# A change to a kernel

A Trainium2 kernel in raw Bass. Each change is traced through the code before it is run; then its result is given, and at the end why.

## The inputs

From the reference program:

~~~python
kernel_name = 'mk_adaln_d2_jaxref_r8_e86b7f'
~~~

The reference program's inputs, by name, type and shape:

~~~text
L0_attn_x: float32 [8, 1024, 128]
L0_attn_Wq: float32 [512, 128]
L0_attn_Wk: float32 [512, 128]
L0_attn_Wv: float32 [1024, 128]
L0_ffn_w_q: float32 [128, 2048]
L0_ffn_bn_gamma: float32 [2048]
L0_ffn_bn_beta: float32 [2048]
L0_ffn_keys: float32 [8, 32, 2, 128]
L0_ffn_down_embed: float32 [1024, 128]
L0_ffn_up_embed: float32 [1024, 128]
L0_c: float32 [8, 128]
L0_wmod: float32 [128, 768]
L1_attn_W_qkva: float32 [384, 128]
L1_attn_gamma: float32 [128]
L1_ffn_W_r: float32 [128, 128]
L1_ffn_W_k: float32 [128, 128]
L1_ffn_W_v: float32 [128, 128]
L1_ffn_mu_r: float32 [128]
L1_ffn_mu_k: float32 [128]
L1_c: float32 [8, 128]
L1_wmod: float32 [128, 768]
~~~

## The kernel

This version passes the check below. Parts that the changes do not touch are left out, as marked.

~~~python
from contextlib import ExitStack
import concourse.bass as bass
from concourse import mybir
P = 128
B, N, D = 8, 1024, 128
TB = N // P
TT = B * TB
H, R = 8, 64
G = 16
NK, TOPK = 32, 8
STEPS_LOOP = 79
LN_EPS, BN_EPS, NORM_EPS = 1e-5, 1e-5, 1e-12
HALF = N // 2
ALU = mybir.AluOpType
ACT = mybir.ActivationFunctionType
AX = mybir.AxisListType
F32 = mybir.dt.float32
F32R = mybir.dt.float32r
BF16 = mybir.dt.bfloat16
U32 = mybir.dt.uint32
def spread(ap, axis, count):
    ap = ap.unsqueeze(axis)
    shape = list(ap.shape)
    shape[axis] = count
    return ap.broadcast_to(shape)
class Chain:
    def __init__(self, eng, sem, base):
        self.eng, self.sem, self.base, self.n = eng, sem, base, 0
    def __call__(self, instruction):
        self.n += 1
        instruction.then_inc(self.sem, 1)
        self.eng.wait_ge(self.sem, self.base + self.n)
# ... lines 33 to 45 left out
def build_modulation(nc, tag, cT, wmod, mod, last_gate, ones, banks):
    with ExitStack() as ctx:
        c_sb = ctx.enter_context(nc.sbuf_tensor(f"c_sb{tag}", [P, B], F32))
        w_sb = ctx.enter_context(nc.sbuf_tensor(f"wmod_sb{tag}", [P, 6 * D], F32))
        e_sb = ctx.enter_context(nc.sbuf_tensor(f"e_sb{tag}", [P, 3, B], F32))
        scb = ctx.enter_context(nc.sbuf_tensor(f"scb{tag}", [P, B, P], F32))
        tmp = ctx.enter_context(nc.sbuf_tensor(f"gate_tmp{tag}", [P, 2, B, D], F32))
        loaded = ctx.enter_context(nc.semaphore(f"mod_loaded{tag}"))
        exp_done = ctx.enter_context(nc.semaphore(f"mod_exp{tag}"))
        silu_ready = ctx.enter_context(nc.semaphore(f"mod_silu{tag}"))
        bank_full = ctx.enter_context(nc.semaphore(f"mod_full{tag}"))
        bank_free = ctx.enter_context(nc.semaphore(f"mod_free{tag}"))
        steps = ctx.enter_context(nc.semaphore(f"mod_steps{tag}"))
        block = ctx.enter_context(nc.Block())
        @block.sync
        def _(sp):
            sp.dma_start(c_sb[:], cT).then_inc(loaded, 16)
            sp.dma_start(w_sb[:], wmod).then_inc(loaded, 16)
        @block.scalar
        def _(act):
            act.wait_ge(loaded, 32)
            nc.scalar.activation(e_sb[:, 0, :], c_sb[:], ACT.Exp, scale=-1.0).then_inc(exp_done, 1)
        @block.tensor
        def _(pe):
            pe.wait_ge(loaded, 32)
            pe.wait_ge(silu_ready, 1)
            for b in range(B):
                if b >= 2:
                    pe.wait_ge(bank_free, b - 1)
                for k in range(2):
                    mm = nc.tensor.matmul(banks[b % 2][:, k * 512:k * 512 + 384], scb[:, b, :],
                                          w_sb[:, k * 384:(k + 1) * 384], start=True, stop=True)
                mm.then_inc(bank_full, 1)
        @block.vector
        def _(dve):
            link = Chain(dve, steps, 0)
            if ones is not None:
                link(nc.vector.memset(ones[:], 1.0))
            dve.wait_ge(exp_done, 1)
            link(nc.vector.tensor_scalar(e_sb[:, 1, :], e_sb[:, 0, :], 1.0, None, ALU.add))
            link(nc.vector.reciprocal(e_sb[:, 2, :], e_sb[:, 1, :]))
            link(nc.vector.tensor_tensor(e_sb[:, 1, :], e_sb[:, 2, :], c_sb[:], ALU.mult))
            nc.vector.tensor_copy(scb[:], spread(e_sb[:, 1, :], 2, P)).then_inc(silu_ready, 1)
            for b in range(B):
                dve.wait_ge(bank_full, b + 1)
                chunks = [banks[b % 2][:, k * 512:k * 512 + 384].rearrange("p (j d) -> p j d", j=3) for k in range(2)]
                nc.vector.tensor_copy(mod[:, 0:3, b, :], chunks[0]).then_inc(steps, 1)
                nc.vector.tensor_copy(mod[:, 3:5, b, :], chunks[1][:, 0:2]).then_inc(steps, 1)
                link.n += 2
                nc.vector.tensor_copy(last_gate[:, b, :], chunks[1][:, 2]).then_inc(bank_free, 1)
            dve.wait_ge(bank_free, B)
            dve.wait_ge(steps, link.n)
            for j in (1, 4):
                link(nc.vector.tensor_scalar(mod[:, j], mod[:, j], 1.0, None, ALU.add))
            for g in (mod[:, 2], last_gate[:]):
                link(nc.vector.tensor_scalar(tmp[:, 0], g, 0.0, 2.0, ALU.is_ge, ALU.mult))
                link(nc.vector.scalar_tensor_tensor(tmp[:, 1], g, -1.0, g, ALU.mult, ALU.max))
                link(nc.vector.tensor_scalar(tmp[:, 1], tmp[:, 1], 0.25, None, ALU.max))
                link(nc.vector.scalar_tensor_tensor(g, tmp[:, 0], -1.0, tmp[:, 1], ALU.add, ALU.mult))
def build_attention(nc, x_dram, w_qk, wv, xt, mod, ident, ident_dram, half_neg, bank2, ring, obank, x_scratch):
    with ExitStack() as ctx:
        def sb(name, shape, dt=F32):
            return ctx.enter_context(nc.sbuf_tensor(name, shape, dt))
        def sem(name):
            return ctx.enter_context(nc.semaphore(name))
# ... lines 111 to 154 left out
        def iteration_uses(b, h):
            g, last = b * H + h, b == B - 1
            found = []
            if not (last and h == H - 1):
                found += [("a", g + 1, i, k) for i in range(TB) for k in range(2)]
                found += [("v", g + 1, k) for k in range(2)] + [("r", g + 1)]
            if h == H - 2 and not last:
                found += [("t", b + 1, k) for k in range(2)]
            if not (last and h >= H - 2):
                found += [("p", g + 2, k) for k in range(2)]
            return found
# ... lines 166 to 174 left out
        def located(b, kind, ahead, *rest):
            b1 = b if isinstance(b, int) else 1
            return place[(kind, (b1 + ahead if kind == "t" else b1 * H + ahead), *rest)]
        def shift(b, value, per):
            return value if isinstance(b, int) else (b - 1) * per + value
        def bank_of(at):
            return at % 2
        def filled(b, at):
            return shift(b, at // 2 + 1, per_batch // 2)
# ... lines 184 to 194 left out
        def batches(eng, body):
            body(0, True, False)
            with eng.Fori(1, B - 1) as b:
                body(b, False, False)
            body(B - 1, False, True)
        def product_at(s):
            if s >= 10:
                return 0, 0, s - 10
            return (1, 1, s - 2) if s >= 2 else (1, 0, s + 6)
        block = ctx.enter_context(nc.Block())
        @block.sync
        def _(sp):
            sp.dma_start(xt[:, 0:TB, :], x_dram[:, 0:TB, :]).then_inc(x_loaded, 16)
            sp.dma_start(w_qk_sb[:], w_qk).then_inc(w_loaded, 16)
            sp.dma_start(ident[:], ident_dram).then_inc(w_loaded, 16)
            sp.dma_start(wv_sb[:], wv).then_inc(w_loaded, 16)
            for b in range(1, B):
                sp.dma_start(xt[:, b * TB:(b + 1) * TB, :], x_dram[:, b * TB:(b + 1) * TB, :]).then_inc(x_loaded, 16)
            def max_row(g, h):
                sp.wait_ge(neg_ready, g + 2)
                for i in range(TB):
                    sp.dma_start(q_lm[h % 2][R:R + 1, i * P:(i + 1) * P].bitcast(F32), neg_max[i:i + 1, :].bitcast(F32)).then_inc(row_ready, 16)
            def body(b, first, last):
                for h in range(H):
                    if h == 1 and not first:
                        sp.wait_ge(x_ready, b)
                        sp.dma_start(x_scratch[:, bass.ds((b - 1) * TB, TB), :], xt[:, bass.ds((b - 1) * TB, TB), :]).then_inc(x_stored, 16)
                    if not (last and h == H - 1):
                        max_row(b * H + h + 1, h + 1)
            max_row(0, 0)
            batches(sp, body)
            sp.wait_ge(x_ready, B)
            sp.dma_start(x_scratch[:, (B - 1) * TB:, :], xt[:, (B - 1) * TB:, :]).then_inc(x_stored, 16)
        @block.gpsimd
        def _(pool):
            for s in primed:
                nc.gpsimd.sem_inc(s, 1)
            pool.wait_ge(consts, 5)
            def rstd(n):
                pool.wait_ge(var_ready, n)
                nc.gpsimd.tensor_tensor(stats[:, 3, :], stats[:, 2, :], half_neg[:, 0:TB], ALU.pow).then_inc(rstd_ready, 1)
            def second_k(g, h):
                pool.wait_ge(hi_ready, 6 * g + 6)
                if not (isinstance(g, int) and g < 2):
                    pool.wait_ge(st_full[3], 4 * (g - 1))
                nc.gpsimd.sem_inc(turns, 1)
                nc.gpsimd.tensor_copy(k_h1[h % 2][0:R, :], k_hl[h % 2][0:R, :].bitcast(F32)).then_inc(k2_ready, 1)
            def body(b, first, last):
                for h in range(H):
                    g = b * H + h
                    for s in range(2 * TB):
                        if s == 4 and not (last and h == H - 1):
                            second_k(g + 1, h + 1)
                        if not first and h == 2 and s == 1:
                            rstd(2 * b + 1)
                        if not last and h == 4 and s == 1:
                            rstd(2 * b + 2)
            rstd(1)
            second_k(0, 0)
            batches(pool, body)
            rstd(2 * B)
        @block.scalar
        def _(act):
            def wait_full(b, at):
                act.wait_ge(ring_full[bank_of(at)], filled(b, at))
            def turned_h(b, ahead):
                for k in range(2):
                    at = located(b, "t", ahead, k)
                    wait_full(b, at)
                    nc.scalar.activation(hT[:, k * HALF:(k + 1) * HALF], ring[bank_of(at)][:], ACT.Copy).then_inc(hT_ready, 1)
            def q_and_k(b, h):
                s = h % 2
                if not (isinstance(b, int) and b * H + h < 2):
                    act.wait_ge(st_full[3], 4 * (b * H + h - 1))
                for k in range(2):
                    cols = slice(k * HALF, (k + 1) * HALF)
                    at = located(b, "p", h, k)
                    wait_full(b, at)
                    bank = ring[bank_of(at)]
                    nc.scalar.activation(q_hh[s][0:R, cols], bank[0:R, :], ACT.Copy).then_inc(hi_ready, 1)
                    nc.scalar.activation(k_hl[s][0:R, cols], bank[R:P, :], ACT.Copy).then_inc(hi_ready, 1)
                    nc.scalar.activation(q_hh[s][R:P, cols], bank[0:R, :], ACT.Copy).then_inc(hi_ready, 1)
            def v_out(b, h):
                g = b * H + h
                if not (isinstance(b, int) and g < 2):
                    act.wait_ge(o_full[1], 4 * (g - 1))
                for k in range(2):
                    at = located(b, "v", h, k)
                    wait_full(b, at)
                    nc.scalar.activation(v_one[h % 2][:, 4 * k:4 * k + 4, 0:D], ring[bank_of(at)][:].rearrange("p (m d) -> p m d", m=4), ACT.Copy).then_inc(v_ready, 1)
            def negated_max(b, h):
                at = located(b, "r", h)
                wait_full(b, at)
                act.wait_ge(row_ready, (b * H + h) * 16 * TB + 1)
                nc.scalar.activation(neg_max[:], ring[bank_of(at)][0:TB, 0:P], ACT.Copy, scale=-1.0).then_inc(neg_ready, 1)
            def exponentials(b, h, s):
                g, half, i = b * H + h, s // TB, s % TB
                if i == 0 and not (isinstance(b, int) and g == 0):
                    act.wait_ge(o_full[1], 2 * (2 * g + half) - 2)
                act.wait_ge(st_full[s % 4], 4 * g + s // 4 + 1)
                nc.scalar.activation(probs[:, half, i, :], st[s % 4], ACT.Exp).then_inc(st_free[s % 4], 1)
            def body(b, first, last):
                for h in range(H):
                    more = not (last and h == H - 1)
                    for s in range(2 * TB):
                        exponentials(b, h, s)
                        if s == 12 and more:
                            v_out(b, h + 1)
                        if s == 13 and more:
                            negated_max(b, h + 1)
                        if s == 14 and h == H - 2 and not last:
                            turned_h(b, 1)
                    if not (last and h >= H - 2):
                        q_and_k(b, h + 2)
            act.wait_ge(consts, 5)
            turned_h(0, 0)
            q_and_k(0, 0)
            v_out(0, 0)
            negated_max(0, 0)
            q_and_k(0, 1)
            batches(act, body)
# ... lines 316 to 323 left out
            def wait_full(b, at):
                dve.wait_ge(ring_full[bank_of(at)], filled(b, at))
# ... lines 326 to 348 left out
            def tiles_of(b):
                return xt[:, bass.ds(b * TB, TB), :] if not isinstance(b, int) else xt[:, b * TB:(b + 1) * TB, :]
            def row(j, b):
                return spread(mod[:, j, bass.ds(b, 1), :].rearrange("p o d -> p (o d)"), 1, TB)
            def first_norm(link, n, b, count):
                norm_step(link, n, tiles_of(b), h_tok[:], row(1, b), row(0, b), count, h_ready)
            def second_norm(link, n, b, count):
                norm_step(link, n, tiles_of(b), tiles_of(b), row(4, b), row(3, b), count, h2_ready, (x_stored, 16 * b + 16))
            def q_and_k(b, h):
                s, g = h % 2, b * H + h
                if not (isinstance(b, int) and g < 2):
                    dve.wait_ge(st_full[3], 4 * (g - 1))
                for k in range(2):
                    cols = slice(k * HALF, (k + 1) * HALF)
                    bank = ring[bank_of(located(b, "p", h, k))]
                    dve.wait_ge(hi_ready, 6 * g + 3 * k + 3)
                    nc.vector.tensor_tensor(q_lm[s][0:R, cols], bank[0:R, :], q_hh[s][0:R, cols].bitcast(F32), ALU.subtract).then_inc(lo_ready, 1)
                    nc.vector.tensor_tensor(k_hl[s][R:P, cols], bank[R:P, :], k_hl[s][0:R, cols].bitcast(F32), ALU.subtract).then_inc(lo_ready, 1)
            def row_maxima(b, h, i):
                if i == 0 and not (isinstance(b, int) and b * H + h == 0):
                    dve.wait_ge(max_ready, b * H + h)
                for k in range(2):
                    at = located(b, "a", h, i, k)
                    wait_full(b, at)
                    nc.vector.tensor_reduce(maxes[:, i, k:k + 1], ring[bank_of(at)][:], AX.X, ALU.max).then_inc(rows_maxed, 1)
            def whole_max(b, h):
                g = b * H + h
                dve.wait_ge(rows_maxed, (g + 1) * 2 * TB + 1)
                if not (isinstance(b, int) and g == 0):
                    dve.wait_ge(neg_ready, g + 1)
                nc.vector.tensor_tensor(row_max[:], maxes[:, :, 0], maxes[:, :, 1], ALU.max).then_inc(max_ready, 1)
# ... lines 380 to 390 left out
            def residual(link, b):
                for r in range(2):
                    dve.wait_ge(o_read[r], (b + 1) * (4 * H) + 1)
                link(nc.vector.tensor_tensor(acc[:], acc[:], row(2, b), ALU.mult))
                nc.vector.tensor_tensor(tiles_of(b), tiles_of(b), acc[:], ALU.add).then_inc(x_ready, 1)
                dve.wait_ge(x_ready, b + 1)
# ... lines 397 to 450 left out
            def take(b, at):
                if at >= 2:
                    sem_, count = released(b, at - 2)
                    pe.wait_ge(sem_, count + 1)
                return ring[bank_of(at)]
            def give(at, instruction):
                instruction.then_inc(ring_full[bank_of(at)], 1)
            def turn_h(b, ahead):
                pe.wait_ge(h_ready, b + ahead + 1)
                for k in range(2):
                    at = located(b, "t", ahead, k)
                    bank = take(b, at)
                    for i in range(4):
                        mm = nc.tensor.transpose(bank[:, i * P:(i + 1) * P], h_tok[:, 4 * k + i, :], ident[:])
                    give(at, mm)
            def q_and_k(b, h, batch):
                pe.wait_ge(hT_ready, 2 * batch + 3)
                for k in range(2):
                    at = located(b, "p", h, k)
                    bank = take(b, at)
                    give(at, nc.tensor.matmul(bank[:], w_qk_sb[:, h % H, :], hT[:, k * HALF:(k + 1) * HALF], start=True, stop=True))
            def v_of(b, h):
                for k in range(2):
                    at = located(b, "v", h, k)
                    bank = take(b, at)
                    for i in range(4):
                        t = 4 * k + i
                        mm = nc.tensor.matmul(bank[:, i * D:(i + 1) * D], hT[:, t * P:(t + 1) * P], wv_sb[:, h % H, :], start=True, stop=True)
                    give(at, mm)
            def score_rows(b, h, i):
                s = h % 2
                if i == 0:
                    pe.wait_ge(lo_ready, (b * H + h) * 4 + 5)
                for k in range(2):
                    at = located(b, "a", h, i, k)
                    bank = take(b, at)
                    give(at, nc.tensor.matmul(bank[:], q_hh[s][:, i * P:(i + 1) * P], k_hl[s][:, k * HALF:(k + 1) * HALF], start=True, stop=True))
            def turn_max(b, h):
                pe.wait_ge(max_ready, b * H + h + 1)
                at = located(b, "r", h)
                bank = take(b, at)
                give(at, nc.tensor.transpose(bank[0:TB, 0:P], row_max[:], ident[:]))
            def scores(b, h, s):
                g, w, half, i = b * H + h, h % 2, s // TB, s % TB
                if s == 0:
                    pe.wait_ge(row_ready, (g + 1) * (16 * TB) + 1)
                    pe.wait_ge(k2_ready, g + 1)
                if not (isinstance(g, int) and g == 0 and s < 4):
                    pe.wait_ge(st_free[s % 4], 4 * g + s // 4 + 1)
                keys, queries = slice(i * P, (i + 1) * P), slice(half * HALF, (half + 1) * HALF)
                nc.tensor.matmul(st[s % 4], k_hl[w][:, keys], q_hh[w][:, queries], start=True, stop=False)
                nc.tensor.matmul(st[s % 4], k_h1[w][:, keys], q_lm[w][:, queries], start=False, stop=True).then_inc(st_full[s % 4], 1)
# ... lines 503 to 545 left out
def build_product_key_table(nc, a, hc, ones, half_neg, ident, banks, wide, w_eff, sim_bias, mean_col):
    ntok = TT * P
    with ExitStack() as ctx:
        def sb(name, shape, dt=F32):
            return ctx.enter_context(nc.sbuf_tensor(name, shape, dt))
        def sem(name):
            return ctx.enter_context(nc.semaphore(name))
# ... lines 553 to 580 left out
        def _(sp):
            for dst, src in ((wq_sb, "w_q"), (wqT, "w_qT"), (keysT, "keysT"), (gamma, "bn_gamma"), (beta, "bn_beta")):
                sp.dma_start(dst[:], a[src]).then_inc(loaded, 16)
        @block.gpsimd
        def _(pool):
            pool.wait_ge(var_ready, 1)
            nc.gpsimd.tensor_tensor(var[:, 2, :], var[:, 1, :], half_neg[:, 0:G], ALU.pow).then_inc(rstd_ready, 1)
        @block.vector
        def _(dve):
            link = Chain(dve, steps, 0)
            dve.wait_ge(loaded, 80)
            nc.vector.tensor_copy(beta_b[:], spread(beta[:], 2, P)).then_inc(beta_ready, 1)
            dve.wait_ge(sum_done, 1)
            nc.vector.tensor_scalar(mean_b[:], banks[0][:, 0:D], 1.0 / ntok, None, ALU.mult).then_inc(mean_ready, 1)
            dve.wait_ge(mean_ready, 1)
            for b in range(B):
                tiles = slice(b * TB, (b + 1) * TB)
                nc.vector.tensor_tensor(hc[:, tiles, :], hc[:, tiles, :], spread(mean_b[:], 1, TB), ALU.subtract).then_inc(hc_ready, 1)
            dve.wait_ge(turned, 1)
            link(nc.vector.tensor_copy(mean_col[:], banks[1][:, 0:1]))
            dve.wait_ge(gram_done, 1)
            nc.vector.tensor_scalar(cov[:], banks[0][:, 0:D], 1.0 / ntok, None, ALU.mult).then_inc(cov_ready, 1)
            for k in range(4):
                groups = slice(4 * k, 4 * k + 4)
                dve.wait_ge(wc_full, k + 1)
                nc.vector.tensor_tensor(prod[:], banks[2 + k % 2][:].rearrange("p (g d) -> p g d", g=4), wqT[:, groups, :], ALU.mult).then_inc(wc_read, 1)
                dve.wait_ge(wc_read, k + 1)
                link(nc.vector.tensor_reduce(var[:, 0, groups], prod[:], AX.X, ALU.add))
            nc.vector.tensor_scalar(var[:, 1, :], var[:, 0, :], BN_EPS, None, ALU.add).then_inc(var_ready, 1)
            dve.wait_ge(rstd_ready, 1)
            link(nc.vector.tensor_tensor(var[:, 3, :], var[:, 2, :], gamma[:], ALU.mult))
            nc.vector.tensor_tensor(keys_s[:], keysT[:], spread(var[:, 3, :], 2, NK), ALU.mult).then_inc(keys_ready, 1)
            dve.wait_ge(tables_done, 1)
            link(nc.vector.tensor_copy(w_eff[:], wide[:, 0:512]))
            dve.wait_ge(tables_done, 2)
            link(nc.vector.tensor_copy(sim_bias[:], wide[:, 512:1024]))
        @block.tensor
        def _(pe):
            for t in range(TT):
                mm = nc.tensor.matmul(banks[0][:, 0:D], ones[:], hc[:, t, :], start=(t == 0), stop=(t == TT - 1))
            mm.then_inc(sum_done, 1)
            pe.wait_ge(mean_ready, 1)
            nc.tensor.transpose(banks[1][:, 0:P], mean_b[:], ident[:]).then_inc(turned, 1)
            for t in range(TT):
                if t % TB == 0:
                    pe.wait_ge(hc_ready, t // TB + 1)
                mm = nc.tensor.matmul(banks[0][:, 0:D], hc[:, t, :], hc[:, t, :], start=(t == 0), stop=(t == TT - 1))
            mm.then_inc(gram_done, 1)
            pe.wait_ge(loaded, 80)
            pe.wait_ge(cov_ready, 1)
            for k in range(4):
                if k >= 2:
                    pe.wait_ge(wc_read, k - 1)
                for g in range(4):
                    mm = nc.tensor.matmul(banks[2 + k % 2][:, g * D:(g + 1) * D], wq_sb[:, 4 * k + g, :], cov[:], start=True, stop=True)
                mm.then_inc(wc_full, 1)
            pe.wait_ge(keys_ready, 1)
            for g in range(G):
                mm = nc.tensor.matmul(wide[:, g * NK:(g + 1) * NK], wqT[:, g, :], keys_s[:, g, :], start=True, stop=True)
            mm.then_inc(tables_done, 1)
            pe.wait_ge(beta_ready, 1)
            for g in range(G):
                mm = nc.tensor.matmul(wide[:, 512 + g * NK:512 + (g + 1) * NK], beta_b[:, g, :], keysT[:, g, :], start=True, stop=True)
            mm.then_inc(tables_done, 1)
PAIRS = TT // 2
STEPS_HOTS = 3
def build_experts(nc, a, x2, x_scratch, hc, ident, ones, banks, wide, w_eff, sim_bias, mean_col):
    with ExitStack() as ctx:
        def sb(name, shape, dt=F32):
            return ctx.enter_context(nc.sbuf_tensor(name, shape, dt))
        def sem(name):
            return ctx.enter_context(nc.semaphore(name))
        low_hot = sb("low_hot", [P, P, P], BF16)
        low_ids = sb("low_ids", [P, P, P], BF16)
        count = sb("count", [P, P])
        half_mask = sb("half_mask", [P, 2])
        mask_b = sb("mask_b", [P, 2, P], BF16)
        downT = sb("downT", [P, 1024])
        up = sb("up", [P, 8, D])
        hcT = sb("hcT", [P, 2 * P])
        hT = sb("pk_hT", [P, 2 * P])
# ... lines 662 to 677 left out
        tot = sb("tot", [P, 2, 2 * H])
        ids = sb("ids", [P, 2, P], BF16)
        rest = sb("rest", [P, P])
        parts = sb("parts", [P, 3, P], BF16)
# ... lines 682 to 685 left out
        loaded = sem("ex_loaded")
        stage_ready = sem("ex_stage")
        x_back = sem("ex_x_back")
        turns = sem("ex_turns")
# ... lines 690 to 693 left out
        hT_ready = sem("ex_hT")
        sims_full = sem("ex_sims_full")
        sims_read = sem("ex_sims_read")
        less_max = sem("ex_less_max")
        exp_done = sem("ex_exp")
        to_turn_ready = sem("ex_to_turn")
        turned = sem("ex_turned")
        ids_ready = sem("ex_ids")
        parts_ready = sem("ex_parts")
        rest_ready = sem("ex_rest")
        hots_ready = sem("ex_hots")
        g_full = sem("ex_g_full")
        g_ready = sem("ex_g_ready")
        w_full = sem("ex_w_full")
        z_ready = sem("ex_z")
        out_full = sem("ex_out_full")
        out_read = sem("ex_out_read")
        sim_bank = [banks[2], banks[3]]
        turn_bank, h_bank = banks[0], banks[1]
        block = ctx.enter_context(nc.Block())
        @block.sync
        def _(sp):
            sp.dma_start(count[:], a["count"]).then_inc(loaded, 16)
            sp.dma_start(half_mask[:], a["half_mask"]).then_inc(loaded, 16)
            sp.dma_start(downT[:], a["downT"]).then_inc(loaded, 16)
            sp.dma_start(up[:], a["up"]).then_inc(loaded, 16)
            sp.dma_start(x2[:], x_scratch).then_inc(x_back, 16)
            sp.wait_ge(x_back, 16)
        @block.scalar
        def _(act):
            def front(u):
                act.wait_ge(turned_h, u + 1)
                nc.scalar.activation(hcT[:], h_bank[:, 0:2 * P], ACT.Copy).then_inc(hT_ready, 1)
                nc.scalar.activation(hT[:], h_bank[:, 0:2 * P], ACT.Identity, bias=mean_col[:]).then_inc(hT_ready, 1)
                for q in range(2):
                    act.wait_ge(sims_full, 2 * u + q + 1)
                    nc.scalar.activation(sims[:, q].rearrange("p s h k -> p (s h k)"), sim_bank[q][:], ACT.Copy).then_inc(sims_read, 1)
                act.wait_ge(less_max, u + 1)
                nc.scalar.activation(expd[:], expd[:], ACT.Exp).then_inc(exp_done, 1)
            def turned_ids(u):
                act.wait_ge(turned, u + 1)
                nc.scalar.activation(ids[:], turn_bank[:, 0:256].rearrange("p (s t) -> p s t", s=2), ACT.Copy).then_inc(ids_ready, 1)
                nc.scalar.activation(parts[:, 0, :], turn_bank[:, 256:384], ACT.Copy).then_inc(parts_ready, 1)
                act.wait_ge(rest_ready, u + 1)
                nc.scalar.activation(parts[:, 1, :], rest[:], ACT.Copy).then_inc(parts_ready, 1)
            def activations(u):
                for k in range(2):
                    act.wait_ge(g_full, 2 * u + k + 1)
                    nc.scalar.activation(act_g[:, 4 * k:4 * k + 4, :], wide[k][:].rearrange("p (e t) -> p e t", e=4),
                                         ACT.Gelu_apprx_tanh).then_inc(g_ready, 1)
            def back(u):
                act.wait_ge(out_full, u + 1)
                nc.scalar.activation(hc[:, bass.ds(2 * u, 2), :], sim_bank[0][:, 0:256].rearrange("p (q d) -> p q d", q=2), ACT.Copy).then_inc(out_read, 1)
            act.wait_ge(loaded, 64)
            nc.scalar.sem_inc(out_read, 1)
            front(0)
            turned_ids(0)
            with act.Fori(0, PAIRS - 1) as u:
                activations(u)
                front(u + 1)
                turned_ids(u + 1)
                back(u)
            activations(PAIRS - 1)
            back(PAIRS - 1)
        @block.vector
        def _(dve):
            def front(u, base):
                link = Chain(dve, steps, base)
                dve.wait_ge(sims_read, 2 * u + 2)
                nc.vector.sem_inc(apart, 1)
                for q in range(2):
                    for s in range(2):
                        for h in range(H):
                            last = nc.vector.max(top[:, s, q, h, :], sims[:, q, s, h, :])
                link(last)
                nc.vector.sem_inc(apart, 1)
                for q in range(2):
                    for s in range(2):
                        for h in range(H):
                            last = nc.vector.max_index(top_i[:, s, q, h, :], top[:, s, q, h, :], sims[:, q, s, h, :])
                link(last)
                topv = top[:].rearrange("p s q h k -> p s (q h) k")
                nc.vector.tensor_copy(top_f[:], top_i[:].rearrange("p s q h k -> p s k (q h)")).then_inc(steps, 1)
                link.n += 1
                link(nc.vector.tensor_tensor(cand[:], spread(topv[:, 0], 3, TOPK), spread(topv[:, 1], 2, TOPK), ALU.add))
                nc.vector.sem_inc(apart, 1)
                for g in range(2 * H):
                    last = nc.vector.max(best[:, g, :], cand[:, g].rearrange("p i j -> p (i j)"))
                link(last)
                nc.vector.sem_inc(apart, 1)
                for g in range(2 * H):
                    last = nc.vector.max_index(best_i[:, g, :], best[:, g, :], cand[:, g].rearrange("p i j -> p (i j)"))
                link(last)
                nc.vector.tensor_tensor(expd[:], best[:], spread(best[:, :, 0], 2, TOPK), ALU.subtract).then_inc(less_max, 1)
                nc.vector.tensor_scalar(rank_u[:, 0], best_i[:], 3, None, ALU.logical_shift_right).then_inc(steps, 1)
                link.n += 1
                link(nc.vector.tensor_scalar(rank_u[:, 1], best_i[:], 7, None, ALU.bitwise_and))
                link(nc.vector.tensor_copy(rank_f[:].rearrange("p s (k g) -> p s k g", k=TOPK), rank_u[:].rearrange("p s g k -> p s k g")))
                link(nc.vector.tensor_tensor(hot[:], spread(rank_f[:], 2, TOPK), spread(low_ids[:, 0:TOPK, :], 1, 2), ALU.is_equal))
                hot4 = hot[:].rearrange("p s j (k g) -> p (s j) k g", k=TOPK)
                link(nc.vector.tensor_tensor(hot4, hot4, spread(top_f[:].rearrange("p s j g -> p (s j) g"), 2, TOPK), ALU.mult))
                link(nc.vector.tensor_tensor(hot[:, :, 0:4], hot[:, :, 0:4], hot[:, :, 4:8], ALU.add))
                link(nc.vector.tensor_tensor(hot[:, :, 0:2], hot[:, :, 0:2], hot[:, :, 2:4], ALU.add))
                link(nc.vector.tensor_tensor(chosen[:], hot[:, :, 0], hot[:, :, 1], ALU.add))
                link(nc.vector.scalar_tensor_tensor(chosen_u[:, 0, :], chosen[:, 0, :], float(NK), chosen[:, 1, :], ALU.mult, ALU.add))
                nc.vector.tensor_scalar(chosen_u[:, 1, :], chosen_u[:, 0, :], 127, None, ALU.bitwise_and).then_inc(steps, 1)
                link.n += 1
                link(nc.vector.tensor_scalar(chosen_u[:, 2, :], chosen_u[:, 0, :], 7, None, ALU.logical_shift_right))
                nc.vector.tensor_copy(to_turn[:, 0:2, :], chosen_u[:, 1:3, :]).then_inc(steps, 1)
                link.n += 1
                dve.wait_ge(exp_done, u + 1)
                link(nc.vector.tensor_reduce(tot[:, 0, :], expd[:], AX.X, ALU.add))
                link(nc.vector.reciprocal(tot[:, 1, :], tot[:, 0, :]))
                nc.vector.tensor_tensor(to_turn[:, 2, :].rearrange("p (k g) -> p g k", g=2 * H), expd[:],
                                        spread(tot[:, 1, :], 2, TOPK), ALU.mult).then_inc(to_turn_ready, 1)
                return link.n
            def one_hots(u, base):
                link = Chain(dve, steps, base)
                dve.wait_ge(ids_ready, u + 1)
                nc.vector.tensor_tensor(low_hot[:], spread(ids[:, 0, :], 1, P), low_ids[:], ALU.is_equal).then_inc(hots_ready, 1)
                dve.wait_ge(parts_ready, 2 * u + 1)
                nc.vector.tensor_tensor(rest[:], turn_bank[:, 256:384], parts[:, 0, :], ALU.subtract).then_inc(rest_ready, 1)
                nc.vector.tensor_tensor(high_hot[:], spread(ids[:, 1, :], 1, 8), low_ids[:, 0:8, :], ALU.is_equal).then_inc(steps, 1)
                link.n += 1
                dve.wait_ge(rest_ready, u + 1)
                dve.wait_ge(parts_ready, 2 * u + 2)
                link(nc.vector.tensor_tensor(parts[:, 2, :], rest[:], parts[:, 1, :], ALU.subtract))
                link(nc.vector.tensor_tensor(parts_m[:], spread(parts[:], 2, 2), spread(mask_b[:], 1, 3), ALU.mult))
                nc.vector.tensor_tensor(value_hot[:], spread(high_hot[:], 1, 6),
                                        spread(parts_m[:].rearrange("p s q t -> p (s q) t"), 2, 8), ALU.mult).then_inc(hots_ready, 1)
                return link.n
            def weigh(u):
                dve.wait_ge(g_ready, 2 * u + 2)
                for k in range(4):
                    dve.wait_ge(w_full, 4 * u + k + 1)
                    tok = slice(32 * k, 32 * k + 32)
                    w = wide[k // 2][:, 512 * (k % 2):512 * (k % 2) + 512].rearrange("p (t q e) -> p q e t", q=2, e=8)
                    for q in range(2):
                        nc.vector.tensor_tensor(z[:, :, q, tok], w[:, q], act_g[:].rearrange("p e (q t) -> p e q t", q=2)[:, :, q, tok],
                                                ALU.mult).then_inc(z_ready, 1)
            dve.wait_ge(loaded, 64)
            nc.vector.tensor_copy(low_ids[:], spread(count[:], 2, P)).then_inc(consts, 1)
            nc.vector.tensor_copy(mask_b[:], spread(half_mask[:], 2, P)).then_inc(consts, 1)
            dve.wait_ge(consts, 2)
            n_front = front(0, 0)
            n_all = n_front + STEPS_HOTS
            with dve.Fori(0, PAIRS - 1) as u:
                base = u * n_all + n_front
                n = one_hots(u, base)
                assert n == STEPS_HOTS, n
                assert front(u + 1, base + n) == n_front
                weigh(u)
            one_hots(PAIRS - 1, (PAIRS - 1) * n_all + n_front)
            weigh(PAIRS - 1)
        @block.tensor
        def _(pe):
            def front(u):
                again = not isinstance(u, int)
                for q in range(2):
                    if not again:
                        src = hc[:, 2 * u + q, :]
                    else:
                        src = hc_stage[:, q, :]
                    mm = nc.tensor.transpose(h_bank[:, q * P:(q + 1) * P], src, ident[:])
                mm.then_inc(turned_h, 1)
                pe.wait_ge(hT_ready, 2 * u + 1)
                if again:
                    pe.wait_ge(out_read, u)
                for q in range(2):
                    nc.tensor.matmul(sim_bank[q][:], hcT[:, q * P:(q + 1) * P], w_eff[:], start=True, stop=False)
                    nc.tensor.matmul(sim_bank[q][:], ones[0:1, :], sim_bias[0:1, :], start=False, stop=True).then_inc(sims_full, 1)
            def activations(u):
                pe.wait_ge(hT_ready, 2 * u + 2)
                for k in range(2):
                    for e in range(4):
                        col = (4 * k + e) * P
                        mm = nc.tensor.matmul(wide[k][:, e * 2 * P:(e + 1) * 2 * P], downT[:, col:col + P], hT[:], start=True, stop=True)
                    mm.then_inc(g_full, 1)
            def turn(u):
                pe.wait_ge(to_turn_ready, u + 1)
                for s in range(3):
                    mm = nc.tensor.transpose(turn_bank[:, s * P:(s + 1) * P], to_turn[:, s, :], ident[:])
                mm.then_inc(turned, 1)
            def expert_weights(u):
                pe.wait_ge(hots_ready, 2 * u + 2)
                pe.wait_ge(g_ready, 2 * u + 2)
                for t in range(P):
                    col = 512 * (t // 32 % 2) + 16 * (t % 32)
                    for part in range(3):
                        mm = nc.tensor.matmul(wide[t // 64][:, col:col + 16], low_hot[:, :, t],
                                              value_hot[:, 2 * part:2 * part + 2, :, t].rearrange("p q e -> p (q e)"),
                                              start=(part == 0), stop=(part == 2))
                    if t % 32 == 31:
                        mm.then_inc(w_full, 1)
            def combine(u):
                pe.wait_ge(z_ready, 8 * u + 8)
                pe.wait_ge(sims_read, 2 * min(u + 2, PAIRS) if isinstance(u, int) else 2 * u + 4)
                for q in range(2):
                    for e in range(8):
                        mm = nc.tensor.matmul(sim_bank[0][:, q * D:(q + 1) * D], z[:, e, q, :], up[:, e, :], start=(e == 0), stop=(e == 7))
                mm.then_inc(out_full, 1)
            pe.wait_ge(loaded, 64)
            front(0)
            turn(0)
            with pe.Fori(0, PAIRS - 1) as u:
                activations(u)
                pe.wait_ge(stage_ready, u + 1)
                front(u + 1)
                expert_weights(u)
                turn(u + 1)
                combine(u)
            activations(PAIRS - 1)
            expert_weights(PAIRS - 1)
            combine(PAIRS - 1)
        @block.gpsimd
        def _(pool):
            with pool.Fori(0, PAIRS - 1) as u:
                pool.wait_ge(turned_h, u + 1)
                nc.gpsimd.sem_inc(turns, 1)
                nc.gpsimd.tensor_copy(hc_stage[:], hc[:, bass.ds(2 * u + 2, 2), :]).then_inc(stage_ready, 1)
STEPS_SCAN = 24
def build_second_layer(nc, a, xt, hc, gate0, mod, gate1, ident, half_neg, ring, obank, wide, out):
    with ExitStack() as ctx:
        def sb(name, shape, dt=F32):
            return ctx.enter_context(nc.sbuf_tensor(name, shape, dt))
        def sem(name):
            return ctx.enter_context(nc.semaphore(name))
        w_qkva = sb("w_qkva", [P, 3 * D])
        w_rkv = sb("w_rkv", [P, 3, D])
        cols = sb("cols", [P, 4])
        centred = sb("l1_centred", [P, TB, D])
        stats = sb("l1_stats", [P, 4, TB])
        norms = sb("norms", [P, 4, TB])
        half_pos = sb("half_pos", [P, TB])
        h_tok = sb("l1_h", [P, TB, D])
# ... lines 929 to 960 left out
        def _(sp):
            sp.dma_start(w_qkva[:], a["w_qkva"]).then_inc(loaded, 16)
            sp.dma_start(w_rkv[:], a["w_rkv"]).then_inc(loaded, 16)
            sp.dma_start(cols[:, 0:3], a["cols"]).then_inc(loaded, 16)
            with sp.Fori(0, B) as b:
                sp.wait_ge(x_ready, b + 1)
                sp.dma_start(out[:, bass.ds(b * TB, TB), :], xt[:, bass.ds(b * TB, TB), :]).then_inc(stored, 16)
            sp.wait_ge(stored, 16 * B)
        @block.gpsimd
        def _(pool):
            pool.wait_ge(consts, 3)
            with pool.Fori(0, B) as b:
                pool.wait_ge(var_ready, 3 * b + 1)
                nc.gpsimd.tensor_tensor(stats[:, 3, :], stats[:, 2, :], half_neg[:, 0:TB], ALU.pow).then_inc(rstd_ready, 1)
                pool.wait_ge(var_ready, 3 * b + 2)
                nc.gpsimd.tensor_tensor(norms[:, 1, :], norms[:, 0, :], half_pos[:], ALU.pow).then_inc(rstd_ready, 1)
                pool.wait_ge(var_ready, 3 * b + 3)
                nc.gpsimd.tensor_tensor(stats[:, 3, :], stats[:, 2, :], half_neg[:, 0:TB], ALU.pow).then_inc(rstd_ready, 1)
                pool.wait_ge(rk_ready, 4 * b + 4)
                nc.gpsimd.tensor_tensor(kact[:], kact[:], kact[:], ALU.mult).then_inc(kact_ready, 1)
        @block.scalar
        def _(act):
            act.wait_ge(consts, 3)
            with act.Fori(0, B) as b:
                for k in range(2):
                    half = slice(k * HALF, (k + 1) * HALF)
                    act.wait_ge(turned, 4 * b + k + 1)
                    nc.scalar.activation(xnT[:, half], ring[k][:], ACT.Copy, scale=cols[:, 3:4]).then_inc(hT_ready, 1)
                for k in range(2):
                    half = slice(k * HALF, (k + 1) * HALF)
                    act.wait_ge(qkva_full, 2 * b + k + 1)
                    nc.scalar.activation(decay[:, half], obank[k][:], ACT.Sigmoid).then_inc(decay_ready, 1)
                for k in range(2):
                    act.wait_ge(turned, 4 * b + k + 3)
                    nc.scalar.activation(shifted[:, 1 + k * HALF:1 + (k + 1) * HALF], ring[k][:], ACT.Copy).then_inc(hT_ready, 1)
                for k in range(2):
                    half = slice(k * HALF, (k + 1) * HALF)
                    act.wait_ge(rk_full, 2 * b + k + 1)
                    nc.scalar.activation(kact[:, half], wide[1][:, half], ACT.Relu).then_inc(rk_ready, 1)
                    nc.scalar.activation(rgate[:, half], wide[0][:, half], ACT.Sigmoid).then_inc(rk_ready, 1)
        @block.vector
        def _(dve):
            nc.vector.memset(half_pos[:], 0.5).then_inc(consts, 1)
            nc.vector.memset(shifted[:, 0:1], 0.0).then_inc(consts, 1)
            dve.wait_ge(loaded, 48)
            nc.vector.tensor_scalar(cols[:, 3:4], cols[:, 0:1], float(D) ** 0.5, None, ALU.mult).then_inc(consts, 1)
            with dve.Fori(0, B) as b:
                link = Chain(dve, steps, b * STEPS_SCAN)
                xb = xt[:, bass.ds(b * TB, TB), :]
                def row(m):
                    return spread(m[:, bass.ds(b, 1), :].rearrange("p o d -> p (o d)"), 1, TB)
                link(nc.vector.tensor_tensor(centred[:], hc[:, bass.ds(b * TB, TB), :], row(gate0), ALU.mult))
                link(nc.vector.tensor_tensor(xb, xb, centred[:], ALU.add))
                nc.vector.sem_inc(apart, 1)
                link(layernorm(nc, dve, link, xb, centred[:], stats, h_tok[:], row(mod[:, 1]), row(mod[:, 0]), var_ready, rstd_ready, 3 * b + 1))
                link(nc.vector.tensor_tensor(centred[:], h_tok[:], h_tok[:], ALU.mult))
                nc.vector.tensor_reduce(norms[:, 0, :], centred[:], AX.X, ALU.add).then_inc(var_ready, 1)
                dve.wait_ge(rstd_ready, 3 * b + 2)
                link(nc.vector.tensor_scalar(norms[:, 2, :], norms[:, 1, :], NORM_EPS, None, ALU.max))
                link(nc.vector.reciprocal(norms[:, 3, :], norms[:, 2, :]))
                nc.vector.tensor_tensor(h_tok[:], h_tok[:], spread(norms[:, 3, :], 2, D), ALU.mult).then_inc(h_ready, 1)
                for k in range(2):
                    half = slice(k * HALF, (k + 1) * HALF)
                    dve.wait_ge(decay_ready, 2 * b + k + 1)
                    link(nc.vector.tensor_tensor_scan(y[:, half], decay[:, half], wide[1][:, half], 0.0 if k == 0 else y[:, HALF - 1:HALF], ALU.mult, ALU.add))
                for k in range(2):
                    half = slice(k * HALF, (k + 1) * HALF)
                    nc.vector.tensor_tensor(y[:, half], y[:, half], wide[0][:, half], ALU.mult).then_inc(y_ready, 1)
                for k in range(2):
                    tiles = slice(4 * k, 4 * k + 4)
                    dve.wait_ge(back_full, 4 * b + k + 1)
                    nc.vector.tensor_tensor(centred[:, tiles, :], ring[k][:].rearrange("p (t d) -> p t d", t=4), row(mod[:, 2])[:, tiles, :], ALU.mult).then_inc(back_read, 1)
                dve.wait_ge(back_read, 4 * b + 2)
                link(nc.vector.tensor_tensor(xb, xb, centred[:], ALU.add))
                nc.vector.sem_inc(apart, 1)
                layernorm(nc, dve, link, xb, centred[:], stats, h_tok[:], row(mod[:, 4]), row(mod[:, 3]), var_ready, rstd_ready, 3 * b + 3).then_inc(h_ready, 1)
                dve.wait_ge(hT_ready, 4 * b + 4)
                link(nc.vector.tensor_tensor(diff[:], shifted[:, 1:], shifted[:, 0:N], ALU.subtract))
                for i in range(2):
                    nc.vector.scalar_tensor_tensor(mixed[i][:], diff[:], cols[:, 1 + i:2 + i], shifted[:, 0:N], ALU.mult, ALU.add).then_inc(mixed_ready, 1)
                for k in range(2):
                    half = slice(k * HALF, (k + 1) * HALF)
                    dve.wait_ge(v_full, 2 * b + k + 1)
                    nc.vector.tensor_tensor(rgate[:, half], rgate[:, half], obank[k][:], ALU.mult).then_inc(rv_ready, 1)
                for k in range(2):
                    tiles = slice(4 * k, 4 * k + 4)
                    dve.wait_ge(back_full, 4 * b + k + 3)
                    nc.vector.tensor_tensor(centred[:, tiles, :], ring[k][:].rearrange("p (t d) -> p t d", t=4), row(gate1)[:, tiles, :], ALU.mult).then_inc(back_read, 1)
                dve.wait_ge(back_read, 4 * b + 4)
                nc.vector.tensor_tensor(xb, xb, centred[:], ALU.add).then_inc(x_ready, 1)
                dve.wait_ge(x_ready, b + 1)
                assert link.n == STEPS_SCAN, link.n
        @block.tensor
        def _(pe):
            pe.wait_ge(loaded, 48)
            with pe.Fori(0, B) as b:
                def turn(n):
                    for k in range(2):
                        for i in range(4):
                            mm = nc.tensor.transpose(ring[k][:, i * P:(i + 1) * P], h_tok[:, 4 * k + i, :], ident[:])
                        mm.then_inc(turned, 1)
                def turn_back(src, ready, n):
                    for k in range(2):
                        pe.wait_ge(ready, 2 * b + k + 1)
                        for i in range(4):
                            t = 4 * k + i
                            mm = nc.tensor.transpose(ring[k][:, i * P:(i + 1) * P], src[:, t * P:(t + 1) * P], ident[:])
                        mm.then_inc(back_full, 1)
                pe.wait_ge(h_ready, 2 * b + 1)
                turn(0)
                for k in range(2):
                    half = slice(k * HALF, (k + 1) * HALF)
                    pe.wait_ge(hT_ready, 4 * b + k + 1)
                    for j, bank in enumerate((wide[0][:, half], wide[1][:, half], obank[k][:])):
                        mm = nc.tensor.matmul(bank, w_qkva[:, j * D:(j + 1) * D], xnT[:, half], start=True, stop=True)
                    mm.then_inc(qkva_full, 1)
                turn_back(y, y_ready, 0)
                pe.wait_ge(h_ready, 2 * b + 2)
                turn(1)
                pe.wait_ge(mixed_ready, 2 * b + 2)
                for k in range(2):
                    half = slice(k * HALF, (k + 1) * HALF)
                    for i in range(2):
                        mm = nc.tensor.matmul(wide[i][:, half], w_rkv[:, i, :], mixed[i][:, half], start=True, stop=True)
                    mm.then_inc(rk_full, 1)
                pe.wait_ge(kact_ready, b + 1)
                for k in range(2):
                    half = slice(k * HALF, (k + 1) * HALF)
                    nc.tensor.matmul(obank[k][:], w_rkv[:, 2, :], kact[:, half], start=True, stop=True).then_inc(v_full, 1)
                turn_back(rgate, rv_ready, 1)
def build(nc, args, out):
    with ExitStack() as ctx:
        def sb(name, shape, dt=F32):
            return ctx.enter_context(nc.sbuf_tensor(name, shape, dt))
        bank2 = [ctx.enter_context(nc.psum_tensor(f"bank2_{i}", [P, N], F32)) for i in range(2)]
        ring = [ctx.enter_context(nc.psum_tensor(f"ring{i}", [P, 512], F32)) for i in range(2)]
        obank = [ctx.enter_context(nc.psum_tensor(f"obank{i}", [P, 512], F32)) for i in range(2)]
# ... lines 1098 to 1106 left out
        with nc.sbuf_tensor("mod0", [P, 5, B, D], F32) as mod:
# ... lines 1108 to 1117 left out
def kernel(**inputs):
# ... lines 1119 to 1123 left out
    lay = {
# ... lines 1125 to 1142 left out
        "half_mask": np.tile(np.kron(np.eye(2, dtype=np.float32), np.ones((8, 1), np.float32)), (8, 1)),
# ... lines 1144 to 1147 left out
    for name, v in lay.items():
        v = np.ascontiguousarray(v)
        arrays[f"in_{name}"] = v
        args[name] = nc.dram_tensor(f"in_{name}", v.shape, mybir.dt.from_np(v.dtype), kind="ExternalInput").ap()
    out = nc.dram_tensor("out_x", (128, 64, 128), mybir.dt.float32, kind="ExternalOutput").ap()
# ... lines 1153 to 1156 left out
~~~

## The check

Each version is built for the chip and then run in the instruction-level simulator with its race detector on. The run must end, and the outputs must be finite and agree with the reference within bounds. A version can fail by a data race, a semaphore race, a deadlock, NaN or inf, wrong values, a read of memory that it has not written, or a refusal by the build. The simulator fills memory that was never written with NaN and refuses most reads of bytes that still belong to an earlier tile.

## Change 1, to the kernel above

~~~diff
--- before.py
+++ after.py
@@ -728,6 +728,7 @@
                 for q in range(2):
                     act.wait_ge(sims_full, 2 * u + q + 1)
                     nc.scalar.activation(sims[:, q].rearrange("p s h k -> p (s h k)"), sim_bank[q][:], ACT.Copy).then_inc(sims_read, 1)
+            def exponentials(u):
                 act.wait_ge(less_max, u + 1)
                 nc.scalar.activation(expd[:], expd[:], ACT.Exp).then_inc(exp_done, 1)
             def turned_ids(u):
@@ -743,17 +744,24 @@
                                          ACT.Gelu_apprx_tanh).then_inc(g_ready, 1)
             def back(u):
                 act.wait_ge(out_full, u + 1)
-                nc.scalar.activation(hc[:, bass.ds(2 * u, 2), :], sim_bank[0][:, 0:256].rearrange("p (q d) -> p q d", q=2), ACT.Copy).then_inc(out_read, 1)
+                nc.scalar.activation(hc[:, bass.ds(2 * u, 2), :], turn_bank[:, 0:256].rearrange("p (q d) -> p q d", q=2), ACT.Copy).then_inc(out_read, 1)
             act.wait_ge(loaded, 64)
             nc.scalar.sem_inc(out_read, 1)
             front(0)
+            exponentials(0)
             turned_ids(0)
-            with act.Fori(0, PAIRS - 1) as u:
-                activations(u)
-                front(u + 1)
+            activations(0)
+            front(1)
+            with act.Fori(0, PAIRS - 2) as u:
+                exponentials(u + 1)
                 turned_ids(u + 1)
+                activations(u + 1)
+                front(u + 2)
                 back(u)
+            exponentials(PAIRS - 1)
+            turned_ids(PAIRS - 1)
             activations(PAIRS - 1)
+            back(PAIRS - 2)
             back(PAIRS - 1)
         @block.vector
         def _(dve):
@@ -810,9 +818,9 @@
             def one_hots(u, base):
                 link = Chain(dve, steps, base)
                 dve.wait_ge(ids_ready, u + 1)
-                nc.vector.tensor_tensor(low_hot[:], spread(ids[:, 0, :], 1, P), low_ids[:], ALU.is_equal).then_inc(hots_ready, 1)
                 dve.wait_ge(parts_ready, 2 * u + 1)
                 nc.vector.tensor_tensor(rest[:], turn_bank[:, 256:384], parts[:, 0, :], ALU.subtract).then_inc(rest_ready, 1)
+                nc.vector.tensor_tensor(low_hot[:], spread(ids[:, 0, :], 1, P), low_ids[:], ALU.is_equal).then_inc(hots_ready, 1)
                 nc.vector.tensor_tensor(high_hot[:], spread(ids[:, 1, :], 1, 8), low_ids[:, 0:8, :], ALU.is_equal).then_inc(steps, 1)
                 link.n += 1
                 dve.wait_ge(rest_ready, u + 1)
@@ -857,8 +865,8 @@
                     mm = nc.tensor.transpose(h_bank[:, q * P:(q + 1) * P], src, ident[:])
                 mm.then_inc(turned_h, 1)
                 pe.wait_ge(hT_ready, 2 * u + 1)
-                if again:
-                    pe.wait_ge(out_read, u)
+                if not (isinstance(u, int) and u == 0):
+                    pe.wait_ge(sims_read, 2 * u)
                 for q in range(2):
                     nc.tensor.matmul(sim_bank[q][:], hcT[:, q * P:(q + 1) * P], w_eff[:], start=True, stop=False)
                     nc.tensor.matmul(sim_bank[q][:], ones[0:1, :], sim_bias[0:1, :], start=False, stop=True).then_inc(sims_full, 1)
@@ -871,6 +879,8 @@
                     mm.then_inc(g_full, 1)
             def turn(u):
                 pe.wait_ge(to_turn_ready, u + 1)
+                if not (isinstance(u, int) and u == 0):
+                    pe.wait_ge(out_read, u)
                 for s in range(3):
                     mm = nc.tensor.transpose(turn_bank[:, s * P:(s + 1) * P], to_turn[:, s, :], ident[:])
                 mm.then_inc(turned, 1)
@@ -887,27 +897,37 @@
                         mm.then_inc(w_full, 1)
             def combine(u):
                 pe.wait_ge(z_ready, 8 * u + 8)
-                pe.wait_ge(sims_read, 2 * min(u + 2, PAIRS) if isinstance(u, int) else 2 * u + 4)
+                if not (isinstance(u, int) and u == PAIRS - 1):
+                    pe.wait_ge(parts_ready, 2 * u + 3)
+                    pe.wait_ge(rest_ready, u + 2)
+                else:
+                    pe.wait_ge(out_read, u + 1)
                 for q in range(2):
                     for e in range(8):
-                        mm = nc.tensor.matmul(sim_bank[0][:, q * D:(q + 1) * D], z[:, e, q, :], up[:, e, :], start=(e == 0), stop=(e == 7))
+                        mm = nc.tensor.matmul(turn_bank[:, q * D:(q + 1) * D], z[:, e, q, :], up[:, e, :], start=(e == 0), stop=(e == 7))
                 mm.then_inc(out_full, 1)
             pe.wait_ge(loaded, 64)
             front(0)
             turn(0)
-            with pe.Fori(0, PAIRS - 1) as u:
-                activations(u)
-                pe.wait_ge(stage_ready, u + 1)
-                front(u + 1)
+            activations(0)
+            front(1)
+            with pe.Fori(0, PAIRS - 2) as u:
                 expert_weights(u)
                 turn(u + 1)
+                pe.wait_ge(z_ready, 8 * u + 8)
+                activations(u + 1)
+                pe.wait_ge(stage_ready, u + 1)
+                front(u + 2)
                 combine(u)
+            expert_weights(PAIRS - 2)
+            turn(PAIRS - 1)
+            combine(PAIRS - 2)
             activations(PAIRS - 1)
             expert_weights(PAIRS - 1)
             combine(PAIRS - 1)
         @block.gpsimd
         def _(pool):
-            with pool.Fori(0, PAIRS - 1) as u:
+            with pool.Fori(1, PAIRS - 1) as u:
                 pool.wait_ge(turned_h, u + 1)
                 nc.gpsimd.sem_inc(turns, 1)
                 nc.gpsimd.tensor_copy(hc_stage[:], hc[:, bass.ds(2 * u + 2, 2), :]).then_inc(stage_ready, 1)
~~~

### Trace

1. The hunks, in order.
 - ACT `front` loses its last two lines, which become `exponentials(u)` (`less_max`, `expd`, `exp_done`).
 - ACT `back` reads `turn_bank[:, 0:256]` in place of `sim_bank[0]`. The ACT order becomes a peel of pairs 0 and 1, a loop of PAIRS-2 = 30 trips, and a tail.
 - DVE `one_hots`: `rest` moves ahead of `low_hot`.
 - PE `front`: the wait on `out_read` becomes `sims_read >= 2u`, also for the int u = 1.
 - PE `turn`: a new wait `out_read >= u` for u other than 0.
 - PE `combine`: the wait on `sims_read` goes. New waits are `parts_ready 2u+3` and `rest_ready u+2`, or `out_read u+1` for the last pair. The output goes to `turn_bank`.
 - PE order: a peel, 30 trips with an added `z_ready` wait, and a tail.
 - Pool: the loop is 1..30 instead of 0..30.

2. Staging. PAIRS is 32. PE `front(0)` and `front(1)` have int u, so `again` is False and they read `hc[:, 0:4]` directly. The loop runs u = 0..29 with `front(u + 2)`, pairs 2..31, from `hc_stage`. Pool at u = 1 waits `turned_h >= 2` and copies pair 2, giving `stage_ready` = 1. PE trip 0 waits `stage_ready >= 1`. Pool at u = 2 waits `turned_h >= 3`, so `front(2)` has read the stage before pair 3 overwrites it. The last is Pool u = 30, pair 31, `stage_ready` = 30, and PE trip 29 waits for 30. Counts match. `back(u)` writes columns 2u and 2u+1; pair 1 is read by `front(1)` long before `combine(1)`, and pair u+2 is staged before `front(u+2)`, ahead of `combine(u)`.

3. Is `sims` overwritten while DVE still reads it? ACT `front(u+2)` writes `sims`; DVE `front(u+1)` reads it in `max` and `max_index`. ACT runs `exponentials(u + 1)` earlier in the same trip, waiting `less_max >= u+2`, which DVE raises only after `link(last)` of `max_index` over `sims`. For the peel, `exponentials(0)` precedes `front(1)`. The split keeps the order.

4. `sim_bank`. `combine` no longer uses it, so the only accesses are the PE sims matmuls and the ACT copies. `front(1)` waits `sims_read >= 2`, `front(2)` waits 4, `front(31)` waits 62; each `front` on ACT gives two. Thus the previous pair's copies have finished before the overwrite. The removed `out_read` wait protected the output formerly held there and has moved to `turn`.

5. `h_bank`, `hcT`, `hT`. PE `front(u+2)` overwrites `h_bank`; ACT `front(u+1)` reads it twice. PE `activations(u+1)` sits before it and waits `hT_ready >= 2u+4`, after both reads. For `front(1)`, `activations(0)` waits 2. ACT writes `hT` for u+2 after `turned_h >= u+3`, which PE raises after the `activations(u+1)` matmuls that read `hT`. The Trainium skill says matmuls start and complete in program order, so those reads are finished.

6. `turn_bank` from `turn` to `combine`. Readers after `turn(u+1)` are ACT `ids` (0:256), ACT `parts[:, 0]` (256:384) and DVE `rest` (256:384). Could `combine(u)` write the bank while one still reads, even in other columns? The Trainium skill warns that two engines on one bank and quadrant collide whatever the columns. `combine(u)` waits `parts_ready >= 2u+3`: `turned_ids(u+1)` takes the count from 2u+2 to 2u+3 at `parts[:, 0]`. It also waits `rest_ready >= u+2`, the `rest` of `one_hots(u+1)`. The `ids` read is not directly waited on, but DVE issues that `rest` only after `dve.wait_ge(ids_ready, u + 1)` with its own u one higher, so `ids` is finished through the chain. ACT `parts[:, 1]` reads `rest[:]` in SBUF, not the bank. At u = 30 the waits are 63 and 32; totals are 64 and 32.

7. `turn_bank` from `combine` to the next `turn`. `out_read` starts at 1 by `sem_inc`; `back(u)` brings it to u+2. PE `turn(u+1)` waits `out_read >= u+1`, that is `back(u-1)`. Trip 0: `turn(1)` waits 1, met by the priming. Middle, u = 15: `turn(16)` waits 16, reached by `back(14)`. Tail: `turn(31)` waits 31, reached by `back(29)`. `combine(31)` waits 32, reached by `back(30)`. For `turn(1)` there is no earlier combine, but `to_turn_ready >= 2` comes from DVE `front(1)`, after `one_hots(0)` waited `ids_ready`, `parts_ready` 2 and did `rest`. Each wait precedes the `combine` that allows the next `back`, so increments stay ordered with it, and all come from ACT.

8. Accumulation in the new bank. `combine` uses `start=(e == 0)` per q. The second group's start clears the bank's bits after the first group has ended; its data remain, and each group has its own 128 columns. No open group exists in that bank then, since transposes are complete single writes. Columns 0:256 hold q = 0 and 1, as `back` reads them.

9. `wide` and `act_g`. PE `activations(u+1)` overwrites both halves; DVE `weigh(u)` reads them. The added `pe.wait_ge(z_ready, 8 * u + 8)` covers all eight multiplies. `act_g` for u+1 is written by ACT after `g_full`, hence after the same wait. At the tail `combine(30)` waits `z_ready >= 248` before `activations(31)`. `expert_weights(u+1)` waits `g_ready 2u+4` before covering the bank ACT reads.

10. `z`, `low_hot`, `value_hot`. `weigh(u+1)` writes `z` after `w_full` from `expert_weights(u+1)`, which PE issues after `combine(u)`, so `z` has been read. `one_hots(u+1)` rewrites the hots after `weigh(u)` saw `w_full 4u+4`. The moved `rest` overwrites data last read by ACT `parts[:, 1]` and the linked `parts[:, 2]`; both were waited on in the earlier `one_hots`. `STEPS_HOTS` stays 3: `high_hot` plus two links.

11. Cycle in the first trips? PE: `front(0)`, `turn(0)`, `activations(0)`, `front(1)`. ACT `turned_ids(0)` needs `rest_ready` 1 from DVE `one_hots(0)`, which needs only `ids_ready` 1 and `parts_ready` 1. ACT then does `activations(0)` and `front(1)`. DVE `front(1)` gets `sims_read` 4, gives `less_max` 2; ACT `exponentials(1)` answers; `to_turn_ready` 2 lets `turn(1)` go. PE then needs `z_ready` 8: `weigh(0)` follows DVE `front(1)` and has `w_full` 4 already. ACT `turned_ids(1)` needs `rest_ready` 2 from `one_hots(1)`, after `weigh(0)`. `front(2)` follows; `combine(0)` has `parts_ready` 3 and `rest_ready` 2; `back(0)` follows. DVE `front(2)` waits `exp_done` 3, given after `back(0)`, and `combine(0)` does not need DVE `front(2)`. No cycle.

12. The tail. ACT: `back(29)`, `exponentials(31)`, `turned_ids(31)`, `activations(31)`, `back(30)`, `back(31)`. PE `combine(30)` needs `one_hots(31)`, which follows `weigh(30)` and needs `turned` 32 from `turn(31)`, already issued. `activations(31)` on PE follows without needing `back(30)`; ACT passes `g_full` 64, then `back(30)` has `out_full` 31. `combine(31)` then has `out_read` 32. It ends.

13. Operand legality: ACT reading `turn_bank` in PSUM and PE writing 256 fp32 columns there both repeat existing forms (`ids`, transposes). No buffer grows. The bank list itself is in left-out `build`, but its use for 384 columns is unchanged.

14. Forecast: no fault was found. The riskiest new access is `combine` writing `turn_bank` beside ACT and DVE reads of the same bank; `pe.wait_ge(rest_ready, u + 2)` with `parts_ready`, and `out_read` in `turn`, close it. The version should pass.

Verdict before the run: it passes the check (chance of passing: 90 in 100).

### Result

The version passed the check.

## Why change 1 passed

A near version failed with a data race:

~~~text
PsumBankConflict: PSUM bank conflict (core 0): PE WRITE(ring1) and the earlier Activation READ(ring1) both use PSUM bank 5, partitions 0-31, and nothing orders them: the earlier instruction is Activation instruction #1639 and engine PE is only synchronized with Activation instructions through #1638.
Prior Instruction I-10389 : ACT Activation out=[dt.float32@pk_hT_set:[[256, 128], [1, 256]]] in=[dt.float32@ring1_set:[[512, 128], [1, 256]], dt.float32@mean_col_set:[[1, 128], [1, 1]], 1, 0] func=ActivationFunctionType.Identity  update:S[ex_hT]++1
[cut]
~~~

From that version to this one:

~~~diff
--- before.py
+++ after.py
@@ -905,5 +905,5 @@
                 for q in range(2):
                     for e in range(8):
-                        mm = nc.tensor.matmul(h_bank[:, 256 + q * D:256 + (q + 1) * D], z[:, e, q, :], up[:, e, :], start=(e == 0), stop=(e == 7))
+                        mm = nc.tensor.matmul(turn_bank[:, q * D:(q + 1) * D], z[:, e, q, :], up[:, e, :], start=(e == 0), stop=(e == 7))
                 mm.then_inc(out_full, 1)
             pe.wait_ge(loaded, 64)
~~~

The likeliest break was `combine(u)` writing `turn_bank` while ACT or DVE still read the transposed ids and weights there. `pe.wait_ge(parts_ready, 2 * u + 3)` covers ACT's `parts[:, 0]` read. `pe.wait_ge(rest_ready, u + 2)` covers DVE's `rest` read and, through DVE's own `ids_ready` wait, the `ids` copy. In the other direction, `pe.wait_ge(out_read, u)` in `turn` waits for `back`.

The near version differs only in the target of that matmul, `h_bank[:, 256:...]`. Its message names ring1, ACT's `Identity` read into `pk_hT` (#1639), and PE synchronized only through #1638. That fits the code: `front(u + 2)` waits `hT_ready` at an odd count, the `hcT` copy, and `combine(u)` follows without waiting for the second copy. None of the three waits that `combine(u)` makes there (`z_ready`, `parts_ready`, `rest_ready`) speaks of `hT`. Different columns do not help: the message gives bank 5, partitions 0-31, and the Trainium skill's PSUM page states the same bank-and-quadrant rule.

In this version the next PE write to `h_bank` after that read comes behind `activations`, which waits `hT_ready` 2u + 2. The near version's `back` still read `turn_bank`, so its values would likely be wrong too (its run shows only the race).

On a chip. No chip run of this version is shown, and a pass in the simulator leaves that open.

The trace in hindsight. Step 6 decided it: it asked whether different columns of one bank protect, and traced all three reads of `turn_bank` to combine's waits; step 7 closed the return path. Step 5 states the fact behind the near fault, that `h_bank` is read twice and `activations` covers the second read. Recounted: `parts_ready` 63 of 64 and `rest_ready` 32 of 32 at u = 30; `back(u)` brings `out_read` to u + 2; `combine(30)` waits 248. Step 13 leans on left-out `build` for the banks; the near message shows `h_bank` is ring1. The pass settles the build, the race checks and the absence of deadlock in the simulator.

To carry over. When a matmul output moves to another PSUM bank, list every ACT and DVE read or write of that whole bank, in any columns, and find the wait that covers the last of them on each engine before the matmul's write; a wait on the first of two reads does not cover the second.
